# A change to a kernel

A Trainium2 kernel in Tile for eight cores. Each change is traced through the code before it is run; then its result is given, and at the end why.

## The inputs

From the reference program:

~~~python
kernel_name = 'mk_decoder_postln_d1_seqx_r4_12008f'
~~~

The reference program's inputs, by name, type and shape, before any split over the cores:

~~~text
x: bfloat16 [16, 256, 256]
ctx_1024: bfloat16 [16, 256, 256]
L0_attn_W_in: bfloat16 [1024, 256]
L0_attn_b_in: bfloat16 [1024]
L0_attn_conv_w: bfloat16 [512, 1, 4]
L0_attn_conv_b: bfloat16 [512]
L0_attn_W_ssm: bfloat16 [32, 512]
L0_attn_b_ssm: bfloat16 [32]
L0_attn_A: bfloat16 [32, 32]
L0_attn_Bv: bfloat16 [32]
L0_attn_Cv: bfloat16 [32]
L0_attn_Dv: bfloat16 [512]
L0_attn_W_out: bfloat16 [256, 512]
L0_attn_b_out: bfloat16 [256]
L0_xattn_Wq: bfloat16 [256, 256]
L0_xattn_bq: bfloat16 [256]
L0_xattn_Wk: bfloat16 [256, 256]
L0_xattn_bk: bfloat16 [256]
L0_xattn_Wv: bfloat16 [256, 256]
L0_xattn_bv: bfloat16 [256]
L0_xattn_Wo: bfloat16 [256, 256]
L0_xattn_bo: bfloat16 [256]
L0_ffn_Wr: bfloat16 [256, 8]
L0_ffn_W1: bfloat16 [8, 256, 1024]
L0_ffn_W2: bfloat16 [8, 1024, 256]
~~~

## The kernel

This version passes the check below.

~~~python
from concourse import mybir
import concourse.bass as bass
from concourse.replica_groups import get_cc_xor_peer_info
F32 = mybir.dt.float32
BF = mybir.dt.bfloat16
I32 = mybir.dt.int32
I16 = mybir.dt.int16
AF = mybir.ActivationFunctionType
OP = mybir.AluOpType
ET = mybir.EngineType
AX = mybir.AxisListType
EPS = 1e-5
CAP = 640.0
TINY = 2.0 ** -40
RZ_HI, RZ_LO = 1e20, 1e-30
def input_shard_spec():
    rows = (("core_a", "core_b", "hbm"), None, None)
    return {"x": rows, "ctx_1024": rows}
def kernel(tc, ins, outs):
    with tc.sbuf_pool(name="sb", bufs=1) as pool:
        with tc.manual_schedule(engines={ET.PE, ET.Activation, ET.DVE, ET.Pool}):
            _body(tc, ins, outs[0], pool)
def _body(tc, ins, out, pool):
    nc = tc.nc
    V, S, T, G, SY = nc.vector, nc.scalar, nc.tensor, nc.gpsimd, nc.sync
    m = "L0_attn_"
    a = "L0_xattn_"
    f = "L0_ffn_"
    def sb(shape, dt, name, **k):
        return pool.tile(shape, dt, name=name, **k)
    xf = ins["x"][:, :, :].flatten_outer_dims()
    cf = ins["ctx_1024"][:, :, :].flatten_outer_dims()
    ones = sb([128, 128], BF, "ones")
    V.memset(ones[:], 1.0)
    rows = sb([128, 2, 256], BF, "rows")
    V.memset(rows[:], 0.0)
    xT = sb([128, 2, 512], BF, "xT")
    SY.dma_start_transpose(out=xT[:], in_=xf)
    winT = sb([128, 2, 1024], BF, "winT")
    SY.dma_start_transpose(out=winT[:, :, 0:512], in_=ins[m + "W_in"][0:512, :])
    SY.dma_start_transpose(out=winT[:, :, 512:1024], in_=ins[m + "W_in"][512:1024, :])
    wssmT = sb([128, 4, 32], BF, "wssmT")
    SY.dma_start_transpose(out=wssmT[:], in_=ins[m + "W_ssm"][:, :])
    woutT = sb([128, 4, 512], BF, "woutT")
    SY.dma_start_transpose(out=woutT[:, :, 0:256], in_=ins[m + "W_out"][:, :])
    cwb = sb([128, 16], BF, "cwb")
    pra = sb([12, 128], BF, "pra")
    prb = sb([10, 128], BF, "prb")
    Aw = sb([32, 32], BF, "Aw")
    BC = sb([32, 3], BF, "BC")
    ident = sb([128, 128], BF, "ident")
    G.affine_select(out=ident[:], in_=ones[:], pattern=[[1, 128]], compare_op=OP.is_equal, fill=0.0,
                    base=0, channel_multiplier=-1)
    with nc.allow_non_contiguous_dma(reason="small parameters"):
        S.dma_start(out=Aw[:], in_=ins[m + "A"][:, :])
        G.dma_start(out=BC[:, 0:1], in_=ins[m + "Cv"][:].unsqueeze(1))
        S.dma_start(out=cwb[:].rearrange("p (c k) -> p c k", k=4),
                    in_=ins[m + "conv_w"][:, 0, :].rearrange("(c p) k -> p c k", p=128))
        S.dma_start(out=pra[0:8, :], in_=ins[m + "b_in"][:].rearrange("(c p) -> c p", p=128))
        S.dma_start(out=pra[8:12, :], in_=ins[m + "conv_b"][:].rearrange("(c p) -> c p", p=128))
        S.dma_start(out=rows[0:1, 0, :], in_=ins[m + "b_out"][:].unsqueeze(0))
        S.dma_start(out=rows[0:1, 1, :], in_=ins[a + "bo"][:].unsqueeze(0))
        G.dma_start(out=BC[:, 1:2], in_=ins[m + "Bv"][:].unsqueeze(1))
        G.dma_start(out=BC[:, 2:3], in_=ins[m + "b_ssm"][:].unsqueeze(1))
        G.dma_start(out=prb[0:4, :], in_=ins[m + "Dv"][:].rearrange("(c p) -> c p", p=128))
        G.dma_start(out=prb[4:6, :], in_=ins[a + "bq"][:].rearrange("(c p) -> c p", p=128))
        G.dma_start(out=prb[6:8, :], in_=ins[a + "bk"][:].rearrange("(c p) -> c p", p=128))
        G.dma_start(out=prb[8:10, :], in_=ins[a + "bv"][:].rearrange("(c p) -> c p", p=128))
    ctxT = sb([128, 2, 512], BF, "ctxT")
    SY.dma_start_transpose(out=ctxT[:], in_=cf)
    wT = {}
    for n in ("Wk", "Wv", "Wq", "Wo"):
        wT[n] = sb([128, 2, 256], BF, n + "T")
    SY.dma_start_transpose(out=wT["Wk"][:], in_=ins[a + "Wk"][:, :])
    xn = sb([128, 4, 256], BF, "xn")
    SY.dma_start(out=xn[:], in_=xf.rearrange("(j p) d -> p j d", p=128))
    for n in ("Wv", "Wq", "Wo"):
        SY.dma_start_transpose(out=wT[n][:], in_=ins[a + n][:, :])
    wr = sb([128, 2, 8], BF, "wr")
    SY.dma_start(out=wr[:], in_=ins[f + "Wr"][:, :].rearrange("(k p) e -> p k e", p=128))
    w1 = sb([128, 8, 2, 1024], BF, "w1")
    w2 = sb([128, 8, 8, 256], BF, "w2")
    for e in range(8):
        SY.dma_start(out=w1[:, e, :, :], in_=ins[f + "W1"][e, :, :].rearrange("(k p) f -> p k f", p=128))
        SY.dma_start(out=w2[:, e, :, :], in_=ins[f + "W2"][e, :, :].rearrange("(k p) d -> p k d", p=128))
    rank_a = nc.partition_id(engines=(ET.Activation, ET.SP))
    S.preload_act_table(AF.Silu)
    xhp = sb([128, 4, 2, 260], BF, "xhp")
    V.memset(xhp[:, :, :, 0:3], 0.0)
    vpad = sb([32, 388], BF, "vpad")
    V.memset(vpad[:, 0:131], 0.0)
    emask = sb([128, 2], F32, "emask")
    par = sb([128, 1], I32, "par")
    nhalf = sb([128, 2], F32, "nhalf")
    vaug = sb([128, 4, 16, 17], BF, "vaug")
    cwf = sb([128, 16], F32, "cwf")
    pr = sb([128, 22], F32, "pr")
    dg = sb([128, 16, 128], BF, "dg", tag="dg")
    xs = sb([128, 4, 512], BF, "xs")
    sg = sb([128, 4, 512], BF, "sg", tag="sg")
    g = sb([128, 4, 512], BF, "g", tag="g")
    ident2 = sb([128, 128], BF, "ident2")
    kT = sb([128, 2, 2, 512], BF, "kT")
    bob = sb([128, 256], BF, "bob")
    s = sb([128, 4], F32, "s")
    u = sb([128, 4, 32], BF, "u")
    kp = sb([128, 384], BF, "kp")
    bqk = sb([128, 6], F32, "bqk")
    bvb = sb([128, 2], BF, "bvb")
    bcf = sb([32, 3], F32, "bcf")
    vv = sb([32, 256], F32, "vv")
    pq = [sb([32, 2, 32], F32, f"pq{i}") for i in range(2)]
    x1 = sb([128, 4, 256], BF, "x1")
    x1T = sb([128, 2, 512], BF, "x1T")
    qT = sb([128, 2, 512], BF, "qT")
    pre1 = sb([128, 4, 256], F32, "pre1", tag="pre1")
    def ln_stats(src, mv, i):
        st = sb([128, 6], F32, "lnst", bufs=3)
        V.bn_stats(out=st[:], in_=src)
        V.bn_aggr(out=mv[i][:], in_=st[:])
        V.tensor_scalar(mv[i][:, 1:2], mv[i][:, 1:2], EPS, None, op0=OP.add)
        G.tensor_tensor(mv[i][:, 1:2], mv[i][:, 1:2], nhalf[:, 0:1], op=OP.pow)
    def ln_apply(dst, src, mv, i):
        V.tensor_scalar(dst, src, mv[i][:, 0:1], mv[i][:, 1:2], op0=OP.subtract, op1=OP.mult)
    def mv_tile(nm):
        return [sb([128, 2], F32, nm, bufs=4) for _ in range(2)]
    def ln1_stt(j, z):
        p = pre1[:, j, :]
        V.scalar_tensor_tensor(p, z[:, 0:256], s[:, j:j + 1], p, op0=OP.mult, op1=OP.add)
    def ln1_pre(j, z, mv):
        ln1_stt(j, z)
        ln_stats(pre1[:, j, :], mv, j % 2)
    def z_mm(j, ps):
        for c in range(4):
            T.matmul(ps[:], g[:, c, j * 128:j * 128 + 128], woutT[:, c, :], start=(c == 0), stop=(c == 3))
            if c == 2:
                T.matmul(ps[:, 256:512], ident2[:], xn[:, j, :], start=False, stop=False)
                T.matmul(ps[:, 256:512], ones[:], rows[:, 0, :], start=False, stop=False)
        S.activation(pre1[:, j, :], ps[:, 256:512], AF.Copy)
    def x1_tr(b, ps):
        for i in range(2):
            for k in range(2):
                T.transpose(ps[:, k * 256 + i * 128:k * 256 + i * 128 + 128], x1[:, 2 * b + i, k * 128:k * 128 + 128], ident[:])
    def q_mm(b, gi, ps):
        for k in range(2):
            T.matmul(ps, wT["Wq"][:, k, gi * 128:gi * 128 + 128], x1T[:, k, b * 256:b * 256 + 256], start=(k == 0), stop=(k == 1))
    def v_mm(j, ps):
        for k in range(2):
            T.matmul(ps, ctxT[:, k, j * 128:j * 128 + 128], wT["Wv"][:, k, :], start=(k == 0), stop=(k == 1))
    with tc.psum_pool(name="psf", bufs=1) as pf:
        def bank(name, dt=F32):
            return pf.tile([128, 512 if dt == F32 else 1024], dt, name=name, tag="p", bufs=8)
        def chain(i):
            n = 1 << i
            ps = bank("pw_ps")
            cur, nxt = pq[i % 2], pq[(i + 1) % 2]
            if n < 128:
                T.matmul(ps[0:32, 0:32], cur[:, 1, :], cur[:, 0, :], start=True, stop=True)
                T.matmul(ps[0:32, 32:64], cur[:, 0, :], cur[:, 1, :], start=True, stop=True)
            T.matmul(ps[0:32, 64:64 + n], cur[:, 1, :], vv[:, 0:n], start=True, stop=True)
            if n < 128:
                V.tensor_copy(nxt[:].rearrange("p a b -> p (a b)"), ps[0:32, 0:64])
            V.tensor_copy(vv[:, n:2 * n], ps[0:32, 64:64 + n])
        def diag(eng, c):
            for i in range(4 * c, 4 * c + 4):
                eng.tensor_scalar(dg[:, i, :], ident[:], cwf[:, i:i + 1], None, op0=OP.mult)
        def xh_mm(c):
            ps = bank("xh_ps")
            for k in range(2):
                T.matmul(ps[:], winT[:, k, c * 128:c * 128 + 128], xT[:, k, :], start=(k == 0), stop=(k == 1))
            dst = xhp[:, c, :, 3:259]
            if c % 2:
                S.activation(dst, ps[:].rearrange("p (b t) -> p b t", b=2), AF.Identity, bias=pr[:, c:c + 1])
            else:
                V.tensor_scalar(dst, ps[:].rearrange("p (b t) -> p b t", b=2), pr[:, c:c + 1], None, op0=OP.add)
        def gate(c):
            ps = bank("gt_ps")
            for k in range(2):
                T.matmul(ps[:], winT[:, k, 512 + c * 128:640 + c * 128], xT[:, k, :], start=(k == 0), stop=(k == 1))
            S.activation(sg[:, c, :], ps[:], AF.Silu, bias=pr[:, 4 + c:5 + c])
        def conv(c):
            ps = bank("cv_ps")
            for k in range(4):
                T.matmul(ps[:], dg[:, c * 4 + k, :], xhp[:, c, :, k:k + 256], start=(k == 0), stop=(k == 3))
            S.activation(xs[:, c, :], ps[:], AF.Silu, bias=pr[:, 8 + c:9 + c])
        cacc = sb([128, 2, 256], F32, "cacc")
        def convd(k):
            src, w = xhp[:, 3, :, k:k + 256], cwf[:, 12 + k:13 + k]
            if k == 0:
                V.tensor_scalar(cacc[:], src, w, None, op0=OP.mult)
            else:
                V.scalar_tensor_tensor(cacc[:], src, w, cacc[:], op0=OP.mult, op1=OP.add)
            if k == 3:
                S.activation(xs[:, 3, :], cacc[:].rearrange("p b t -> p (b t)"), AF.Silu, bias=pr[:, 11:12])
        def gmul(c):
            V.tensor_tensor(g[:, c, :], xs[:, c, :], sg[:, c, :], op=OP.mult)
        V.tensor_copy(pq[0][:, 1, :], Aw[:])
        V.transpose(pq[0][:, 0, :], pq[0][:, 1, :])
        V.tensor_copy(vv[:, 0:1], BC[:, 0:1])
        V.tensor_copy(cwf[:], cwb[:])
        wrm = bank("wrm")
        for i in range(28):
            T.matmul(wrm[:, 0:128], ones[:], ones[:], start=True, stop=True)
        chain(0)
        for i in range(5):
            T.matmul(wrm[:, 0:128], ones[:], ones[:], start=True, stop=True)
        ps = bank("pr_ps", BF)
        T.transpose(ps[:, 0:12], pra[:], ident[0:12, 0:12])
        V.tensor_copy(pr[:, 0:12], ps[:, 0:12])
        diag(G, 2)
        xh_mm(0)
        chain(1)
        xh_mm(1)
        diag(V, 0)
        xh_mm(2)
        xh_mm(3)
        chain(2)
        gate(0)
        diag(V, 1)
        chain(3)
        convd(0)
        convd(1)
        gate(1)
        conv(0)
        chain(4)
        gmul(0)
        convd(2)
        conv(1)
        chain(5)
        gmul(1)
        ps = bank("prb_ps", BF)
        T.transpose(ps[:, 0:10], prb[:], ident[0:10, 0:10])
        V.tensor_copy(pr[:, 12:22], ps[:, 0:10])
        G.tensor_scalar(ident2[:], ident[:], 2.0, None, op0=OP.mult)
        for c in range(4):
            G.tensor_scalar(woutT[:, c, 256:512], woutT[:, c, 0:256], pr[:, 12 + c:13 + c], None, op0=OP.mult)
        gate(2)
        chain(6)
        gate(3)
        convd(3)
        G.iota(par[:], [[0, 1]], base=0, channel_multiplier=1)
        G.memset(nhalf[:], -0.5)
        G.memset(bob[:], 0.0)
        G.memset(vaug[:, :, :, 16:17], 1.0)
        conv(2)
        chain(7)
        V.tensor_copy(bcf[:], BC[:])
        V.tensor_copy(bvb[:], pr[:, 20:22])
        V.tensor_scalar(vpad[:, 131:387], vv[:], bcf[:, 1:2], None, op0=OP.mult)
        gmul(3)
        gmul(2)
        S.preload_act_table(AF.Exp)
        V.tensor_scalar(par[:], par[:], 16, None, op0=OP.bitwise_and)
        V.tensor_scalar(emask[:, 1:2], par[:], 1.0 / 16, None, op0=OP.mult)
        V.tensor_scalar(emask[:, 0:1], emask[:, 1:2], -1.0, 1.0, op0=OP.mult, op1=OP.add)
        V.tensor_scalar(bqk[:, 0:2], pr[:, 16:18], 0.25, None, op0=OP.mult)
        for gi in range(2):
            V.tensor_scalar(bqk[:, 2 + 2 * gi:4 + 2 * gi], emask[:], pr[:, 18 + gi:19 + gi], None, op0=OP.mult)
        kps, kr, ups = [None, None], bank("kr_ps"), bank("u_ps")
        def k_mm(gi):
            kps[gi] = bank("k_ps")
            for k in range(2):
                T.matmul(kps[gi][:], wT["Wk"][:, k, gi * 128:gi * 128 + 128], ctxT[:, k, :], start=(k == 0), stop=(k == 1))
        def k_ev(gi, eo, eng):
            if eng is S:
                S.activation(kT[:, gi, eo, :], kps[gi][:], AF.Identity, scale=emask[:, eo:eo + 1],
                             bias=bqk[:, 2 + 2 * gi + eo:3 + 2 * gi + eo])
            else:
                V.tensor_scalar(kT[:, gi, eo, :], kps[gi][:], pr[:, 18 + gi:19 + gi], emask[:, eo:eo + 1], op0=OP.add, op1=OP.mult)
        def s_mm():
            for k1 in range(32):
                T.matmul(sps[:, 0:4], kp[:, 128 - 4 * k1:256 - 4 * k1], u[:, :, k1], start=(k1 == 0), stop=False)
            for k1 in range(32):
                T.matmul(sps[:, 1:4:2], kp[:, 256 - 4 * k1:384 - 4 * k1], u[:, 0::2, k1], start=False, stop=(k1 == 31))
            V.tensor_copy(s[:], sps[:, 0:4])
        def v_first():
            ps = bank("v_ps")
            for i in range(2):
                v_mm(i, ps[:, i * 256:i * 256 + 256])
            S.activation(vaug[:, 0:2, :, 0:16], ps[:].rearrange("p (j h d) -> p j h d", j=2, d=16), AF.Copy)
        def u_mm(cs):
            for c in cs:
                T.matmul(ups[0:32, :], wssmT[:, c, :], xs[:, c, :], start=(c == 0), stop=(c == 2))
        k_mm(0)
        u_mm((0, 1, 3))
        for k0 in range(4):
            T.matmul(kr[32 * k0:32 * k0 + 32, 0:384], ident[0:32, 0:32], vpad[:, 3 - k0:387 - k0], start=True, stop=True)
        S.activation(kp[:], kr[:, 0:384], AF.Copy)
        u_mm((2,))
        for k0 in range(4):
            dst = u[32 * k0:32 * k0 + 32, :, :].rearrange("p a b -> p (a b)")
            V.tensor_scalar(dst, ups[0:32, k0::4], bcf[:, 2:3], None, op0=OP.add)
        sps = bank("s_ps")
        zp = [bank("z_ps") for _ in range(4)]
        mva, mvb = mv_tile("mv1"), mv_tile("mv1")
        k_ev(0, 0, S)
        k_ev(0, 1, S)
        z_mm(0, zp[0])
        s_mm()
        z_mm(1, zp[1])
        k_mm(1)
        ln1_pre(0, zp[0], mva)
        ln1_pre(1, zp[1], mva)
        z_mm(2, zp[2])
        k_ev(1, 0, S)
        k_ev(1, 1, S)
        z_mm(3, zp[3])
        for j in (0, 1):
            ln_apply(x1[:, j, :], pre1[:, j, :], mva, j % 2)
        ln1_stt(2, zp[2])
        ps = bank("x1t_ps", BF)
        x1_tr(0, ps)
        V.tensor_copy(x1T[:, :, 0:256], ps[:, 0:512].rearrange("p (k t) -> p k t", k=2))
        ln1_stt(3, zp[3])
        v_first()
        qps = [bank("q_ps") for _ in range(2)]
        for gi in range(2):
            q_mm(0, gi, qps[gi][:, 0:256])
        S.activation(qT[:, 0, 0:256], qps[0][:, 0:256], AF.Identity, scale=0.25, bias=bqk[:, 0:1])
        V.tensor_scalar(qT[:, 1, 0:256], qps[1][:, 0:256], pr[:, 16 + 1:16 + 2], 0.25, op0=OP.add, op1=OP.mult)
        ln_stats(pre1[:, 2, :], mvb, 0)
        ln_stats(pre1[:, 3, :], mvb, 1)
    x2 = sb([128, 4, 256], BF, "x2")
    x2T = sb([128, 2, 512], BF, "x2T")
    osb = sb([128, 4, 256], BF, "osb")
    oT = sb([128, 4, 2, 128], BF, "oT")
    units = [(b, gi, eo, ra) for b in range(2) for gi in range(2) for eo in range(2) for ra in range(2)]
    tri = sb([128, 128], BF, "tri")
    G.affine_select(out=tri[:], in_=ones[:], pattern=[[1, 128]], compare_op=OP.is_gt, fill=0.0,
                    base=0, channel_multiplier=-1)
    epst = sb([128, 1], F32, "epst")
    G.memset(epst[:], EPS)
    iot = sb([128, 512], I16, "iot")
    G.iota(iot[:], [[1, 512]], base=0, channel_multiplier=0, allow_small_or_imprecise_dtypes=True)
    w8 = sb([128, 8], F32, "w8")
    G.iota(w8[:], [[-1, 8]], base=8, channel_multiplier=0, allow_small_or_imprecise_dtypes=True)
    xsT = sb([128, 2, 1024], BF, "xsT")
    G.memset(xsT[:, :, 512:1024], 0.0)
    ye7 = [sb([128, 512], BF, f"ye7{i}") for i in range(4)]
    ye = [sb([128, 2, 512], BF, f"ye{i}") for i in range(2)]
    for t in ye + ye7:
        G.memset(t[:], 0.0)
    msk = sb([128, 8, 8], F32, "msk")
    G.iota(msk[:], [[1, 8], [-1, 8]], base=0, channel_multiplier=0, allow_small_or_imprecise_dtypes=True)
    G.tensor_scalar(msk[:], msk[:], 0.0, None, op0=OP.is_gt)
    every = [[sb([128, n, 256], BF, f"every{j}{n}") for n in (3, 4)] for j in range(4)]
    every_t = [t[:] for ts in every for t in ts]
    for t in every_t:
        G.memset(t, 0.0)
    mk = sb([128, 8], F32, "mk")
    pid = G.partition_id()
    G.tensor_copy(mk[:].unsqueeze(1), msk[:, bass.ds(pid, 1), :])
    with tc.psum_pool(name="psa", bufs=1) as pa:
        def mm_ps(name, w, dt=F32):
            return pa.tile([128, 512 if dt == F32 else 1024], dt, name=name, tag=f"mm{w}", bufs=1)
        rza = sb([128, 4, 2, 8], F32, "rza")
        clp = sb([128, 4, 2, 8], F32, "clp")
        bad = sb([128, 4, 2, 8], F32, "bad")
        badc = sb([128, 1], BF, "badc")
        badi = sb([1, 1], I32, "badi")
        sct, pet, avt, mvs, wop, lgp = {}, {}, {}, {}, {}, {}
        def scores(i):
            b, gi, eo, ra = units[i]
            sct[i] = sc = pa.tile([128, 2, 512], F32, name="sc", tag="sc", bufs=2)
            for kt in range(2):
                for r2 in range(2):
                    q = slice(32 * (2 * ra + r2), 32 * (2 * ra + r2) + 32)
                    ks = slice(b * 256 + kt * 128, b * 256 + kt * 128 + 128)
                    T.matmul(sc[:, r2, kt * 256:kt * 256 + 256], kT[q, gi, eo, ks], qT[q, gi, b * 256:b * 256 + 256], start=True, stop=True)
        def expo(i):
            pet[i] = sb([128, 2, 512], BF, "pexp", bufs=3)
            S.activation(pet[i][:], sct[i][:], AF.Exp)
        def avmm(i):
            b, gi, eo, ra = units[i]
            if i % 4 == 0:
                avt[b, gi] = pa.tile([128, 512], F32, name="av", tag="av", bufs=2)
            for r2 in range(2):
                hh = 2 * (2 * ra + r2) + eo
                for qt in range(2):
                    for kt in range(2):
                        o = qt * 136 + hh * 17
                        T.matmul(avt[b, gi][:, o:o + 17], pet[i][:, r2, kt * 256 + qt * 128:kt * 256 + qt * 128 + 128],
                                 vaug[:, b * 2 + kt, gi * 8 + hh, :], start=(kt == 0), stop=(kt == 1))
        def warm(i, n):
            t = avt[i // 8, (i // 4) % 2]
            for _ in range(n):
                T.matmul(t[:, 272:480], ones[:], dg[:, 0:2, 0:104], start=True, stop=True)
        def post_norm(b, k, parts=1):
            avv = avt[b, k][:, 0:272].rearrange("p (q h d) -> p q h d", q=2, d=17)
            rz = rza[:, 2 * b + k, :, :]
            V.reciprocal(rz, avv[:, :, :, 16])
            n = 2 // parts
            for q in range(0, 2, n):
                V.tensor_tensor(osb[:, 2 * b + q:2 * b + q + n, k * 128:k * 128 + 128].rearrange("p q (h d) -> p q h d", d=16),
                                avv[:, q:q + n, :, 0:16], rz[:, q:q + n, :].unsqueeze(3).broadcast_to([128, n, 8, 16]), op=OP.mult)
        def post_ot(b, k, eng):
            ps = mm_ps("ot_ps", 1, BF)
            for i in range(2):
                T.transpose(ps[:, i * 128:i * 128 + 128], osb[:, 2 * b + i, k * 128:k * 128 + 128], ident[:])
            dst = oT[:, 2 * b:2 * b + 2, k, :]
            src = ps[:, 0:256].rearrange("p (j t) -> p j t", j=2)
            if eng is V:
                V.tensor_copy(dst, src)
            else:
                S.activation(dst, src, AF.Copy)
        def wo_part(b, i, ps, part, last):
            if part == 0:
                T.matmul(ps, ident[:], x1[:, 2 * b + i, :], start=True, stop=False)
            elif part == 1:
                T.matmul(ps, ones[:], bob[:], start=False, stop=False)
            else:
                T.matmul(ps, oT[:, 2 * b + i, part - 2, :], wT["Wo"][:, part - 2, :], start=False, stop=(part == 3 and last))
        def post_wo(b, parts):
            for part in parts:
                if part == 0:
                    mvs[b] = mv_tile("mv2")
                    wop[b] = ps = mm_ps("wo_ps", 0)
                    T.matmul(ps[:], ident[:], x1[:, 2 * b:2 * b + 2, :], start=True, stop=False)
                elif part == 1:
                    T.matmul(wop[b][:], ones[:], bob[:].unsqueeze(1).broadcast_to([128, 2, 256]), start=False, stop=False)
                else:
                    for i in range(2):
                        wo_part(b, i, wop[b][:, i * 256:i * 256 + 256], part, i == 1)
                    if part == 3:
                        for i in range(2):
                            ln_stats(wop[b][:, i * 256:i * 256 + 256], mvs[b], i)
        def post_x2(b):
            for i in range(2):
                ln_apply(x2[:, 2 * b + i, :], wop[b][:, i * 256:i * 256 + 256], mvs[b], i)
        def post_x2t(b, eng):
            ps = pa.tile([128, 1024], BF, name="x2t_ps", tag="av", bufs=2)
            for i in range(2):
                for k in range(2):
                    T.transpose(ps[:, k * 256 + i * 128:k * 256 + i * 128 + 128], x2[:, 2 * b + i, k * 128:k * 128 + 128], ident[:])
            dst, src = x2T[:, :, b * 256:b * 256 + 256], ps[:, 0:512].rearrange("p (k t) -> p k t", k=2)
            if eng is V:
                V.tensor_copy(dst, src)
            else:
                S.activation(dst, src, AF.Copy)
        def f_v(j):
            ps = mm_ps("vb_ps", 0)
            v_mm(j, ps[:, 0:256])
            V.tensor_copy(vaug[:, j, :, 0:16], ps[:, 0:256].rearrange("p (h d) -> p h d", d=16))
        def f_ln1():
            for j in (2, 3):
                ln_apply(x1[:, j, :], pre1[:, j, :], mvb, j % 2)
        def f_bo():
            ps = mm_ps("bo_ps", 0)
            for k in range(2):
                T.matmul(ps[0:1, 0:256], bvb[:, k:k + 1], wT["Wo"][:, k, :], start=(k == 0), stop=(k == 1))
            V.tensor_tensor(bob[0:1, :], ps[0:1, 0:256], rows[0:1, 1, :], op=OP.add)
        def f_x1t():
            ps = mm_ps("x1tb_ps", 1, BF)
            x1_tr(1, ps)
            V.tensor_copy(x1T[:, :, 256:512], ps[:, 0:512].rearrange("p (k t) -> p k t", k=2))
        def f_q(gi):
            ps = mm_ps("qb_ps", 1)
            q_mm(1, gi, ps[:, 0:256])
            V.tensor_scalar(qT[:, gi, 256:512], ps[:, 0:256], pr[:, 16 + gi:17 + gi], 0.25, op0=OP.add, op1=OP.mult)
        def safe_attention():
            nm = sb([128, 1], F32, "nm")
            qf, kf = qT[:].rearrange("p g t -> p (g t)"), kT[:].rearrange("p g e t -> p (g e t)")
            vf, of = vaug[:].rearrange("p j h d -> p (j h d)"), osb[:].rearrange("p j d -> p (j d)")
            rz = rza[:, 0, 0, :]
            rm = sb([128, 4], F32, "rm")
            for r in range(4):
                V.tensor_reduce(rm[:, r:r + 1], ident[:, 32 * r:32 * r + 32], AX.X, OP.add)
            with tc.For_i(0, 2) as b, tc.For_i(0, 2) as gi, tc.For_i(0, 2) as qt:
                at = pa.tile([128, 512], F32, name="av", tag="av", bufs=2)
                for hh in range(8):
                    pe = sb([128, 2, 512], BF, "pexp", bufs=3)
                    V.tensor_scalar(pe[:, 0, 256:384], qf[:, bass.ds(gi * 512 + b * 256 + qt * 128, 128)], rm[:, hh // 2:hh // 2 + 1],
                                    None, op0=OP.mult)
                    sc = pa.tile([128, 2, 512], F32, name="sc", tag="sc", bufs=2)
                    T.matmul(sc[:, 0, 0:256], pe[:, 0, 256:384],
                             kf[:, bass.ds(gi * 1024 + b * 256 + (hh % 2) * 512, 256)], start=True, stop=True)
                    V.tensor_reduce(nm[:], sc[:, 0, 0:256], AX.X, OP.max)
                    V.tensor_scalar(nm[:], nm[:], -1.0, None, op0=OP.mult)
                    S.activation(pe[:, 0, 0:256], sc[:, 0, 0:256], AF.Exp, bias=nm[:])
                    tp = mm_ps("tp_ps", 0, BF)
                    for kt in range(2):
                        T.transpose(tp[:, kt * 128:kt * 128 + 128], pe[:, 0, kt * 128:kt * 128 + 128], ident[:])
                    V.tensor_copy(pe[:, 1, 0:256], tp[:, 0:256])
                    for kt in range(2):
                        T.matmul(at[:, hh * 17:hh * 17 + 17], pe[:, 1, kt * 128:kt * 128 + 128],
                                 vf[:, bass.ds(b * 544 + gi * 136 + kt * 272 + hh * 17, 17)], start=(kt == 0), stop=(kt == 1))
                av = at[:, 0:136].rearrange("p (h d) -> p h d", d=17)
                V.reciprocal(rz, av[:, :, 16])
                V.tensor_tensor(of[:, bass.ds(b * 512 + qt * 256 + gi * 128, 128)].rearrange("p (h d) -> p h d", d=16), av[:, :, 0:16],
                                rz.unsqueeze(2).broadcast_to([128, 8, 16]), op=OP.mult)
            for b in range(2):
                for gi in range(2):
                    post_ot(b, gi, V)
                post_wo(b, range(4))
                post_x2(b)
                post_x2t(b, V)
        fill = {0: f_ln1, 1: lambda: f_v(2), 2: f_x1t, 3: lambda: f_v(3), 4: lambda: f_q(0), 5: lambda: (post_wo(0, (0,)), post_norm(0, 0)),
                6: lambda: f_q(1), 7: lambda: (post_ot(0, 0, V), post_wo(0, (1,))), 8: lambda: (post_norm(0, 1), post_wo(0, (2,))),
                9: lambda: post_ot(0, 1, V), 10: lambda: post_wo(0, (3,)), 11: lambda: (post_norm(1, 0), post_x2(0)),
                13: lambda: post_ot(1, 0, V)}
        nopad = (1, 3, 4, 5, 6, 7, 8, 10)
        scores(0)
        scores(1)
        f_bo()
        wps = mm_ps("wrm", 1)
        for _ in range(3):
            T.matmul(wps[:], ones[:], xT[:, 0, :], start=True, stop=True)
        for i in range(16):
            expo(i)
            if i + 2 < 16:
                scores(i + 2)
            avmm(i)
            warm(i, 0 if i in nopad else 2)
            if i in fill:
                fill[i]()
        def sc_ps(name, dt=F32):
            t = pa.tile([128, 2, 512] if dt == F32 else [128, 2, 1024], dt, name=name, tag="sc", bufs=2)
            return t[:, 0, :]
        S.preload_act_table(AF.Sqrt)
        post_norm(1, 1, 2)
        mvs[1] = mv = mv_tile("mv2")
        wo = [sc_ps("wo_ps") for _ in range(2)]
        for i in range(2):
            for part in range(3):
                wo_part(1, i, wo[i][:, 0:256], part, False)
        for i in range(2):
            ps = mm_ps("ot_ps", i, BF)
            T.transpose(ps[:, 0:128], osb[:, 2 + i, 128:256], ident[:])
            if i:
                V.tensor_copy(oT[:, 2 + i, 1, :], ps[:, 0:128])
            else:
                S.activation(oT[:, 2 + i, 1, :], ps[:, 0:128], AF.Copy)
        post_x2t(0, S)
        V.tensor_scalar(clp[:], rza[:], RZ_HI, RZ_LO, op0=OP.min, op1=OP.max)
        for i in range(2):
            wo_part(1, i, wo[i][:, 0:256], 3, True)
        warm(15, 10)
        def bns(i):
            V.bn_stats(out=st2[i][:], in_=wo[i][:, 0:256])
        def agg(i):
            V.bn_aggr(out=mv[i][:], in_=st2[i][:])
            S.activation(mv[i][:, 1:2], mv[i][:, 1:2], AF.Sqrt, bias=epst[:])
        def rec(i):
            V.reciprocal(mv[i][:, 1:2], mv[i][:, 1:2])
        def fin2(i):
            ln_apply(x2[:, 2 + i, :], wo[i][:, 0:256], mv, i)
            ps = mm_ps("x2t_ps", 1 - i, BF)
            for k in range(2):
                T.transpose(ps[:, k * 128:k * 128 + 128], x2[:, 2 + i, k * 128:k * 128 + 128], ident[:])
            dst, src = x2T[:, :, (2 + i) * 128:(2 + i) * 128 + 128], ps[:, 0:256].rearrange("p (k t) -> p k t", k=2)
            S.activation(dst, src, AF.Copy)
        st2 = [sb([128, 6], F32, "lnst", bufs=3) for _ in range(2)]
        bns(0)
        V.tensor_tensor(bad[:], rza[:], clp[:], op=OP.not_equal)
        agg(0)
        bns(1)
        V.tensor_reduce(badc[:], bad[:].rearrange("p a q h -> p (a q h)"), AX.X, OP.max)
        rec(0)
        agg(1)
        flp = mm_ps("flag_ps", 0)
        T.matmul(flp[0:1, 0:1], badc[:], ones[:, 0:1], start=True, stop=True)
        warm(15, 4)
        fin2(0)
        V.tensor_copy(badi[:], flp[0:1, 0:1])
        rec(1)
        fin2(1)
        warm(15, 2)
        flag = nc.values_load(badi[0:1, 0:1], engines=(ET.PE, ET.Activation, ET.DVE, ET.Pool, ET.SP), min_val=0, max_val=128,
                              skip_runtime_bounds_check_because="count of 128 flags")
        with tc.If(flag > 0):
            safe_attention()
    yT = sb([128, 2, 1024], BF, "yT", tag="dg")
    def bc8(t):
        return t.unsqueeze(2).broadcast_to([128, 4, 8])
    with tc.psum_pool(name="psm", bufs=1) as pm_:
        def f1_ps(name, dt=F32):
            return pm_.tile([128, 2, 512] if dt == F32 else [128, 2048], dt, name=name, tag="f1", bufs=3)
        def f2_ps(name, i, dt=F32):
            return pm_.tile([128, 512] if dt == F32 else [128, 1024], dt, name=name, tag=f"f2{i}", bufs=1)
        w8b = w8[:].unsqueeze(1).broadcast_to([128, 4, 8])
        wps = f1_ps("wps")
        def warm2(n):
            for _ in range(n):
                T.matmul(wps[:, 0, :], ones[:], qT[:, 0, :], start=True, stop=True)
        lgp = f2_ps("lg_ps", 0)
        for j in range(4):
            for k in range(2):
                T.matmul(lgp[:, j * 8:j * 8 + 8], x2T[:, k, j * 128:j * 128 + 128], wr[:, k, :], start=(k == 0), stop=(k == 1))
        lg = lgp[:, 0:32].rearrange("p (j e) -> p j e", e=8)
        mx = sb([128, 4], F32, "mx")
        V.tensor_reduce(mx[:], lg, AX.X, OP.max)
        dl = sb([128, 4, 8], F32, "dl")
        V.tensor_tensor(dl[:], lg, bc8(mx[:]), op=OP.subtract)
        e8 = sb([128, 4, 8], F32, "e8")
        V.scalar_tensor_tensor(e8[:], dl[:], 0.0, w8b, op0=OP.is_ge, op1=OP.mult)
        m8 = sb([128, 4], F32, "m8")
        V.tensor_reduce(m8[:], e8[:], AX.X, OP.max)
        oh = sb([128, 4, 8], BF, "oh")
        V.tensor_tensor(oh[:], e8[:], bc8(m8[:]), op=OP.is_equal)
        ltm = sb([128, 4, 8], BF, "ltm")
        V.tensor_tensor(ltm[:], w8b, bc8(m8[:]), op=OP.is_lt)
        el = sb([128, 4, 8], F32, "el")
        S.activation(el[:], dl[:], AF.Exp)
        warm2(4)
        rk = f1_ps("rk_ps")[:, 0, :]
        rc = f1_ps("rc_ps")[:, 0, :]
        T.matmul(rk[:, 0:32], tri[:], oh[:].rearrange("p j e -> p (j e)"), start=True, stop=False)
        for q in range(1, 4):
            T.matmul(rk[:, 8 * q:32], ones[:], oh[:, 0:4 - q, :].rearrange("p j e -> p (j e)"), start=False, stop=False)
        for j in range(4):
            T.matmul(rk[:, 0:32], ones[:], ltm[:, j, :].unsqueeze(1).broadcast_to([128, 4, 8]), start=False, stop=(j == 3))
        for j in range(4):
            T.matmul(rc[:, 0:8], ones[:], oh[:, j, :], start=(j == 0), stop=(j == 3))
        for j in range(4):
            T.matmul(rc[:, 8:16], ones[:], ltm[:, j, :], start=(j == 0), stop=(j == 3))
        ci = sb([1, 16], I32, "ci")
        cnt = sb([128, 8], F32, "cnt")
        S.activation(cnt[:], rc[:, 0:8], AF.Copy)
        S.preload_act_table(AF.Sqrt)
        rko = sb([128, 4, 8], F32, "rko")
        V.tensor_tensor(rko[:], rk[:, 0:32].rearrange("p (j e) -> p j e", e=8), oh[:], op=OP.mult)
        off = sb([128, 8], F32, "off")
        pos = sb([128, 4], F32, "pos")
        V.tensor_reduce(pos[:], rko[:], AX.X, OP.add)
        V.tensor_copy(off[:], rc[:, 8:16])
        P = sb([128, 4, 512], BF, "P", tag="sg")
        for j in range(4):
            (G if j == 3 else V).tensor_scalar(P[:, j, :], iot[:], pos[:, j:j + 1], None, op0=OP.is_equal)
            if j == 1:
                V.tensor_scalar(ci[:, 0:8], rc[0:1, 0:8], 1.0, None, op0=OP.max)
                V.tensor_copy(ci[:, 8:16], rc[0:1, 8:16])
        warm2(2)
        allc = sb([128, 8, 8], F32, "allc")
        with tc.collective(replica_groups=[list(range(8))], shared_outs=[allc[:]], sems=1) as cc:
            (recv,) = cc.sems
            cc.remote_dma_broadcast_einops(allc[:], cnt[:], remote_sem=recv, repeat="R p f -> S p R f")
            cc.wait_inc(recv, 16, acquire=[allc[:]])
        x1t = f1_ps("xs_ps")
        xps = [f2_ps("xs_ps", 0)[:], x1t[:, 0, 0:256], f2_ps("xs_ps", 1)[:, 0:256]]
        for j, k in ((0, 0), (0, 1), (1, 0), (1, 1), (2, 0), (3, 0), (2, 1), (3, 1)):
            for g in ((0,), (1, 2))[k]:
                T.matmul(xps[g], x2[:, j, k * 128:k * 128 + 128], P[:, j, (0, 0, 256)[g]:(512, 256, 512)[g]], start=(j == 0), stop=(j == 3))
        why = "expert counts of 512 tokens, clamped to at least 1, and their prefix sums"
        regs = {}
        for eng, et in ((S, ET.Activation), (T, ET.PE), (G, ET.Pool), (V, ET.DVE)):
            src = ci[0:1, 8:16] if eng is G else ci[0:1, 0:16] if eng is V else ci[0:1, 0:8]
            _, regs[et] = nc.values_load_multi_w_load_instructions(
                src, engines=(et,), min_val=0, max_val=512, skip_runtime_bounds_check_because=why)
        nPE, nACT, nDVE = [list(regs[e])[0:8] for e in (ET.PE, ET.Activation, ET.DVE)]
        ofs = list(regs[ET.DVE])[8:16]
        ofp = list(regs[ET.Pool])
        sT = [T.shape_register(e) for e in range(8)]
        sS = [S.shape_register(e) for e in range(8)]
        sV = [V.shape_register(e) for e in range(8)]
        for h in range(2):
            es = range(4 * h, 4 * h + 4)
            T.move_shape([sT[e] for e in es], [[(1, nPE[e])] for e in es])
            S.move_shape([sS[e] for e in es], [[(1, nACT[e]), (512, 2)] for e in es])
            V.move_shape([sV[e] for e in es], [[(1, nDVE[e]), (512, 2)] for e in es])
        sS1 = [S.shape_register(8 + e) for e in range(8)]
        for h in range(2):
            es = range(4 * h, 4 * h + 4)
            S.move_shape([sS1[e] for e in es], [[(1, nACT[e])] for e in es])
        V.tensor_copy(xsT[:, 0, 0:512], xps[0])
        for g in (1, 2):
            S.activation(xsT[:, 1, g * 256 - 256:g * 256], xps[g], AF.Copy)
        PT = sb([128, 4, 512], BF, "PT", tag="g")
        def pt_part(st):
            ptp = f1_ps("PT_ps", BF)
            for j in range(4):
                T.transpose(ptp[:, j * 128:j * 128 + 128], P[:, j, st * 128:st * 128 + 128], ident[:])
            V.tensor_copy(PT[:, st, :], ptp[:, 0:512])
        pt_part(0)
        xe = [sb([128, 2, 512], BF, f"xe{i}") for i in range(4)]
        he = [sb([128, 8, 512], BF, f"he{i}") for i in range(2)]
        def xin(e, k):
            return xsT[:, k, 0:512] if e == 0 else xe[e % 4][:, k, :]
        def load_x(e, eng, o):
            eng.tensor_copy(xe[e % 4][:], xsT[:, :, bass.ds(o[e], 512)])
        def ffn1(e, q):
            ps = f1_ps("f1")
            for i in range(2):
                ft = 2 * q + i
                for k in range(2):
                    T.matmul(ps[:, i, :].shape_from_register(sT[e]), w1[:, e, k, ft * 128:ft * 128 + 128],
                             xin(e, k).shape_from_register(sT[e]), start=(k == 0), stop=(k == 1))
            hv = he[e % 2][:, 2 * q:2 * q + 2, :]
            if q % 2:
                V.tensor_scalar(hv.shape_from_register(sV[e]), ps[:].shape_from_register(sV[e]), 0.0, None, op0=OP.max)
            else:
                S.activation(hv.shape_from_register(sS[e]), ps[:].shape_from_register(sS[e]), AF.Relu)
        def ffn2(e, dm):
            ps = f2_ps("f2", dm)
            for ft in range(8):
                T.matmul(ps[:].shape_from_register(sT[e]), w2[:, e, ft, dm * 128:dm * 128 + 128],
                         he[e % 2][:, ft, :].shape_from_register(sT[e]), start=(ft == 0), stop=(ft == 7))
            dst = yT[:, dm, 0:512] if e == 0 else ye7[2 * e + dm - 12][:] if e >= 6 else ye[e % 2][:, dm, :]
            S.activation(dst.shape_from_register(sS1[e]), ps[:].shape_from_register(sS1[e]), AF.Copy)
        def ycopy(e):
            if e >= 6:
                for k in range(2):
                    V.tensor_copy(yT[:, k, bass.ds(ofs[e], 512)], ye7[2 * e + k - 12][:])
            elif e > 0:
                V.tensor_copy(yT[:, :, bass.ds(ofs[e], 512)], ye[e % 2][:])
        cx = sb([128, 4], F32, "cx")
        cy = sb([128, 4], F32, "cy")
        dc = sb([128, 4, 128], BF, "dc")
        cap = {n: sb(sh, F32, n) for n, sh in dict(sz=[128, 4], pm=[128, 4], ge=[128, 8], gm=[128, 8, 8], gt=[128, 4, 8],
                                                   gr=[128, 4], kept=[128, 4], ep=[128, 4]).items()}
        def capacity(part):
            sz, pm, ge, gm, gt, gr, kept, ep = [cap[n] for n in ("sz", "pm", "ge", "gm", "gt", "gr", "kept", "ep")]
            if part == 0:
                V.tensor_reduce(sz[:], el[:], AX.X, OP.add)
                V.reciprocal(pm[:], sz[:])
                G.tensor_tensor(gm[:], allc[:], mk[:].unsqueeze(2).broadcast_to([128, 8, 8]), op=OP.mult)
            elif part == 1:
                V.tensor_reduce(ge[:], gm[:].rearrange("p r e -> p e r"), AX.X, OP.add)
                G.tensor_tensor(ge[:], ge[:], off[:], op=OP.subtract)
                G.tensor_tensor(gt[:], oh[:], ge[:].unsqueeze(1).broadcast_to([128, 4, 8]), op=OP.mult)
            elif part == 2:
                V.tensor_reduce(gr[:], gt[:], AX.X, OP.add)
                G.tensor_tensor(gr[:], gr[:], pos[:], op=OP.add)
                G.tensor_scalar(kept[:], gr[:], CAP, None, op0=OP.is_lt)
                G.tensor_scalar(cx[:], kept[:], -1.0, 2.0, op0=OP.mult, op1=OP.add)
                G.tensor_tensor(cy[:], kept[:], pm[:], op=OP.mult)
                G.tensor_scalar(cy[:], cy[:], TINY, None, op0=OP.max)
            else:
                V.reciprocal(cy[:], cy[:])
                V.tensor_tensor(cx[:], cx[:], cy[:], op=OP.mult)
                G.tensor_tensor(ep[:], cy[:], cy[:], op=OP.mult)
                G.tensor_scalar(ep[:], ep[:], EPS, None, op0=OP.mult)
                for j in range(4):
                    G.tensor_scalar(dc[:, j, :], ident[:], cx[:, j:j + 1], None, op0=OP.mult)
        ups = []
        def un_x(j):
            ups.append((f1_ps("un_ps")[:, 0, :] if j < 2 else f2_ps("un_ps", j - 2))[:, 0:256])
            T.matmul(ups[j], dc[:, j, :], x2[:, j, :], start=True, stop=False)
        load_x(1, V, ofs)
        for q in range(4):
            ffn1(0, q)
        load_x(2, V, ofs)
        load_x(3, G, ofp)
        load_x(4, G, ofp)
        for e in range(8):
            n = e + 1
            if n < 8:
                ffn1(n, 0)
                ffn1(n, 1)
            ycopy(e - 1)
            if n < 8:
                ffn1(n, 2)
            ffn2(e, 0)
            if n < 8:
                ffn1(n, 3)
            ffn2(e, 1)
            if e == 0:
                pt_part(1)
            if 5 <= e + 4 < 8:
                load_x(e + 4, G, ofp)
            if 1 <= e <= 4:
                capacity(e - 1)
        ys = sb([128, 4, 256], BF, "ys")
        ptps = [f1_ps("PT_ps", BF) for _ in range(2)]
        for i in range(2):
            for j in range(4):
                T.transpose(ptps[i][:, j * 128:j * 128 + 128], P[:, j, (2 + i) * 128:(2 + i) * 128 + 128], ident[:])
        yp = [f2_ps("y_ps", 0, BF), f2_ps("y_ps", 1, BF)]
        yp01 = yp[0][:, 0:512]
        yp23 = yp[1][:, 0:512]
        yp = [yp[h][:, i * 256:i * 256 + 256] for h in range(2) for i in range(2)]
        for k in range(2):
            V.tensor_copy(yT[:, k, bass.ds(ofs[7], 512)], ye7[2 + k][:])
            for st in range(4):
                T.transpose(yp[st][:, k * 128:k * 128 + 128], yT[:, k, st * 128:st * 128 + 128], ident[:])
        V.tensor_copy(PT[:, 2, :], ptps[0][:, 0:512])
        S.activation(PT[:, 3, :], ptps[1][:, 0:512], AF.Copy)
        V.tensor_copy(ys[:, 0:2, :].rearrange("p s d -> p (s d)"), yp01)
        S.activation(ys[:, 2, :], yp[2], AF.Copy)
        V.tensor_copy(ys[:, 3, :], yp[3])
        un_x(0)
        un_x(1)
        fin = sb([128, 4, 256], BF, "fin")
        of = out[:, :, :].flatten_outer_dims().rearrange("(r j p) d -> p r j d", r=8, p=128)
        with tc.collective(replica_groups=[list(range(8))], shared_outs=every_t, sems=8) as cc:
            def send(js):
                for arm in tc.SwitchCoreId([ET.Pool], n=128):
                    r = arm.logical % 8
                    if r == 0:
                        if js[0] == 0:
                            cc.wait_entry_barrier(synchronizes=every_t)
                    else:
                        p = get_cc_xor_peer_info(arm.logical, r, node_id_4=arm.node_id_4)
                        for j in js:
                            cc.remote_dma(every[j][r // 4][:, (r - 1) % 4 if r < 4 else r - 4, :], fin[:, j, :], remote_sem=cc.sems[2 * j + r // 4], pid=p.peer_pid,
                                          routing_id=p.peer_routing_id, dma_engine_mask=p.peer_dma_mask)
            def recv(j, g):
                for arm in tc.SwitchCoreId([ET.Pool], n=128):
                    if arm.logical % 8 == 0:
                        tot = sum(bin(get_cc_xor_peer_info(arm.logical + q, q, node_id_4=arm.node_id_4).peer_dma_mask).count("1")
                                  for q in ((1, 2, 3), (4, 5, 6, 7))[g])
                        cc.wait_inc(cc.sems[2 * j + g], tot, acquire=[every[j][g][:]])
            mv3 = [sb([128, 3], F32, f"mv3{j}") for j in range(4)]
            st3 = [sb([128, 6], F32, f"st3{j}") for j in range(4)]
            def un(j):
                for st in range(4):
                    T.matmul(ups[j], PT[:, st, j * 128:j * 128 + 128], ys[:, st, :], start=False, stop=(st == 3))
            def bns(j):
                V.bn_stats(out=st3[j][:], in_=ups[j])
            def agg(j):
                V.bn_aggr(out=mv3[j][:, 0:2], in_=st3[j][:])
            def root(j):
                S.activation(mv3[j][:, 1:2], mv3[j][:, 1:2], AF.Sqrt, bias=cap["ep"][:, j:j + 1])
            def rec(j):
                V.reciprocal(mv3[j][:, 1:2], mv3[j][:, 1:2])
                if j in (1, 2):
                    V.tensor_scalar(mv3[j][:, 2:3], mv3[j][:, 0:1], mv3[j][:, 1:2], -1.0, op0=OP.mult, op1=OP.mult)
            def apply(j):
                if j in (1, 2):
                    S.activation(fin[:, j, :], ups[j], AF.Identity, scale=mv3[j][:, 1:2], bias=mv3[j][:, 2:3])
                else:
                    V.tensor_scalar(fin[:, j, :], ups[j], mv3[j][:, 0:1], mv3[j][:, 1:2], op0=OP.subtract, op1=OP.mult)
            un(0)
            un(1)
            for i in range(2):
                un_x(2 + i)
                un(2 + i)
            for step, j in ((bns, 0), (agg, 0), (root, 0), (bns, 1), (rec, 0), (agg, 1), (root, 1), (apply, 0), (rec, 1), (apply, 1), (bns, 2),
                            (agg, 2), (root, 2), (bns, 3), (agg, 3), (root, 3), (rec, 2), (apply, 2), (rec, 3), (apply, 3)):
                step(j)
            send((0, 1, 2, 3))
            order = ((0, 0), (1, 0), (0, 1), (1, 1), (2, 0), (3, 0), (2, 1), (3, 1))
            for j, g in order:
                recv(j, g)
            with tc.If(rank_a == 0):
                for i, (j, g) in enumerate(order):
                    for o in {0: (0, 1), 3: (3,)}.get(i, ()):
                        SY.dma_start(out=of[:, 0, o, :], in_=fin[:, o, :])
                    SY.dma_start(out=of[:, 1 + 3 * g:4 + 4 * g, j, :], in_=every[j][g][:])
                S.dma_start(out=of[:, 0, 2, :], in_=fin[:, 2, :])
~~~

## The check

Each version is built for the chip and then run in the instruction-level simulator with its race detector on. The run must end, and the outputs must be finite and agree with the reference within bounds. A version can fail by a data race, a semaphore race, a deadlock, NaN or inf, wrong values, a read of memory that it has not written, or a refusal by the build. The simulator fills memory that was never written with NaN and refuses most reads of bytes that still belong to an earlier tile. Tile gives a tile its slot at its first write; tiles of one tag take their slots in the order in which the code first writes them, while other ready work may be reordered; a deadlock over slots is found when the kernel is built. The race detector takes semaphore waits and drains, with what follows from them, as order. Queue order serves between TensorE's matmuls and transposes, except in the row-tile case below; on another engine it does not order a compute instruction's write after an earlier compute instruction's read, whatever the distance. It also counts as data races, when nothing orders them, two engines on one PSUM bank and 32-partition quadrant, reads included; two matmuls from different row tiles of one tiling mode into one bank and quadrant; and two Pool instructions in which different Q7 cores both read or both write the same 16 partitions, the cores being counted from each operand's start partition. A wait on an engine's compute instruction covers its earlier compute instructions. Most reads of SBUF or PSUM bytes last written under another tensor's name are refused, padding included.

## Change 1, to the kernel above

~~~diff
--- before.py
+++ after.py
@@ -125,8 +125,7 @@
     def mv_tile(nm):
         return [sb([128, 2], F32, nm, bufs=4) for _ in range(2)]
     def ln1_stt(j, z):
-        p = pre1[:, j, :]
-        V.scalar_tensor_tensor(p, z[:, 0:256], s[:, j:j + 1], p, op0=OP.mult, op1=OP.add)
+        V.scalar_tensor_tensor(pre1[:, j, :], z[:, 0:256], s[:, j:j + 1], z[:, 256:512], op0=OP.mult, op1=OP.add)
     def ln1_pre(j, z, mv):
         ln1_stt(j, z)
         ln_stats(pre1[:, j, :], mv, j % 2)
@@ -136,7 +135,6 @@
             if c == 2:
                 T.matmul(ps[:, 256:512], ident2[:], xn[:, j, :], start=False, stop=False)
                 T.matmul(ps[:, 256:512], ones[:], rows[:, 0, :], start=False, stop=False)
-        S.activation(pre1[:, j, :], ps[:, 256:512], AF.Copy)
     def x1_tr(b, ps):
         for i in range(2):
             for k in range(2):
@@ -291,35 +289,32 @@
             dst = u[32 * k0:32 * k0 + 32, :, :].rearrange("p a b -> p (a b)")
             V.tensor_scalar(dst, ups[0:32, k0::4], bcf[:, 2:3], None, op0=OP.add)
         sps = bank("s_ps")
-        zp = [bank("z_ps") for _ in range(4)]
+        zp = [bank("z_ps") for _ in range(3)]
         mva, mvb = mv_tile("mv1"), mv_tile("mv1")
         k_ev(0, 0, S)
         k_ev(0, 1, S)
         z_mm(0, zp[0])
         s_mm()
         z_mm(1, zp[1])
-        k_mm(1)
         ln1_pre(0, zp[0], mva)
         ln1_pre(1, zp[1], mva)
         z_mm(2, zp[2])
+        k_mm(1)
         k_ev(1, 0, S)
         k_ev(1, 1, S)
-        z_mm(3, zp[3])
+        v_first()
         for j in (0, 1):
             ln_apply(x1[:, j, :], pre1[:, j, :], mva, j % 2)
         ln1_stt(2, zp[2])
         ps = bank("x1t_ps", BF)
         x1_tr(0, ps)
         V.tensor_copy(x1T[:, :, 0:256], ps[:, 0:512].rearrange("p (k t) -> p k t", k=2))
-        ln1_stt(3, zp[3])
-        v_first()
         qps = [bank("q_ps") for _ in range(2)]
         for gi in range(2):
             q_mm(0, gi, qps[gi][:, 0:256])
         S.activation(qT[:, 0, 0:256], qps[0][:, 0:256], AF.Identity, scale=0.25, bias=bqk[:, 0:1])
         V.tensor_scalar(qT[:, 1, 0:256], qps[1][:, 0:256], pr[:, 16 + 1:16 + 2], 0.25, op0=OP.add, op1=OP.mult)
         ln_stats(pre1[:, 2, :], mvb, 0)
-        ln_stats(pre1[:, 3, :], mvb, 1)
     x2 = sb([128, 4, 256], BF, "x2")
     x2T = sb([128, 2, 512], BF, "x2T")
     osb = sb([128, 4, 256], BF, "osb")
@@ -441,6 +436,11 @@
             ps = mm_ps("vb_ps", 0)
             v_mm(j, ps[:, 0:256])
             V.tensor_copy(vaug[:, j, :, 0:16], ps[:, 0:256].rearrange("p (h d) -> p h d", d=16))
+        def f_z3():
+            ps = mm_ps("z_ps", 0)
+            z_mm(3, ps)
+            ln1_stt(3, ps)
+            ln_stats(pre1[:, 3, :], mvb, 1)
         def f_ln1():
             for j in (2, 3):
                 ln_apply(x1[:, j, :], pre1[:, j, :], mvb, j % 2)
@@ -494,11 +494,11 @@
                 post_wo(b, range(4))
                 post_x2(b)
                 post_x2t(b, V)
-        fill = {0: f_ln1, 1: lambda: f_v(2), 2: f_x1t, 3: lambda: f_v(3), 4: lambda: f_q(0), 5: lambda: (post_wo(0, (0,)), post_norm(0, 0)),
+        fill = {0: f_z3, 1: lambda: f_v(2), 2: f_ln1, 3: lambda: (f_x1t(), f_v(3)), 4: lambda: f_q(0), 5: lambda: (post_wo(0, (0,)), post_norm(0, 0)),
                 6: lambda: f_q(1), 7: lambda: (post_ot(0, 0, V), post_wo(0, (1,))), 8: lambda: (post_norm(0, 1), post_wo(0, (2,))),
                 9: lambda: post_ot(0, 1, V), 10: lambda: post_wo(0, (3,)), 11: lambda: (post_norm(1, 0), post_x2(0)),
                 13: lambda: post_ot(1, 0, V)}
-        nopad = (1, 3, 4, 5, 6, 7, 8, 10)
+        nopad = (0, 1, 3, 4, 5, 6, 7, 8, 10)
         scores(0)
         scores(1)
         f_bo()
~~~

### Trace

1. The hunks in order.
 - `ln1_stt`: in1 changes from `pre1[:, j, :]` (SBUF F32) to `z[:, 256:512]` (PSUM F32). The output is still `pre1[:, j, :]`.
 - `z_mm`: the `S.activation(pre1[:, j, :], ps[:, 256:512], AF.Copy)` is removed.
 - End of the psf phase: `zp` has 3 tiles, `k_mm(1)` moves after `z_mm(2)`, and `v_first()` moves up. `z_mm(3)`, `ln1_stt(3)` and `ln_stats` of row block 3 leave. Tag "p", 8 buffers.
 - New `f_z3`: tag "mm0", writes `pre1[:, 3, :]` and `mvb[1]`.
 - `fill`: 0 is `f_z3`, 2 is `f_ln1`, 3 is `f_x1t` with `f_v(3)`. `nopad` gains 0.

2. Slots of tag "p". First writes near the end run: k_ps(0), u_ps, kr_ps, z0, s_ps, z1, z2, k_ps(1), v_ps, x1t_ps, q0, q1. With 8 slots, v_ps, x1t_ps, q0 and q1 reuse slots of earlier tiles, of which the first four are k_ps(0), u_ps, kr_ps and z0. The last readers are `k_ev(0, 1, S)`, the four `u` evictions, the `kp` copy and `ln1_stt(0, zp[0])`. Each is issued before the reusing write and waits on nothing later. Could the moved `k_mm(1)` hold PE on an ACT instruction that itself waits for PE? ACT's queue is `k_ev(0,*)`, `k_ev(1,*)`, `v_first`'s copy, and the k evictions need only `k_mm`. No cycle; closed.

3. `s` and the z tiles. `s_mm()` ends with `V.tensor_copy(s[:], sps[:, 0:4])`, which comes before `ln1_pre(0, zp[0], mva)` on DVE, and Tile tracks that dependency. For j=0, 1 and 2, `z_mm` starts the bank with `start=(c == 0)` over 512 columns. The two half-width matmuls at c==2 add to columns 256:512, and c==3 stops. The whole bank is therefore written before the read. Closed.

4. Does losing the ACT copy leave `pre1` unwritten? The old form read `p`; the new form only writes it, by DVE, 256 columns per j. `ln_stats` and `ln_apply` read it afterwards. For j=3 the writer is in `f_z3`, and `f_ln1` now runs at fill 2. No unwritten read of `pre1`; closed.

5. `f_z3` in the psa phase. `mm_ps("z_ps", 0)` gives [128, 512] F32, one bank. The earlier holder of mm0 is `bo_ps`, whose reader is `V.tensor_tensor(bob[0:1, :], ...)`, issued before. The next holder is `vb_ps` from `f_v(2)` at i=1, which waits for `ln1_stt(3, ps)` on DVE. `z_mm(3, ps)` uses `ps[:]` and slices, which a tile takes. Its sources `g`, `woutT`, `ident2`, `xn` and `rows` must still hold their data: `g` shares its tag only with `PT`, and `PT` is first written after routing. Closed.

6. Is `f_z3` in time? At i=0 `pre1[3]` and `mvb[1]` are made. At i=2 `f_ln1` applies j=2 and 3: j=2 has `mvb[0]` from the psf phase, j=3 has `mvb[1]`. At i=3 `f_x1t` transposes `x1[:, 2:4]` into mm1. At i=4 `f_q(0)` makes `qT[:, 0, 256:512]`. The first user is unit 8 (b=1, gi=0), whose `scores(8)` is issued at i=6. At i=6 `f_q(1)` makes gi=1, first read by unit 12 at i=10. At i=3 `f_v(3)` fills `vaug[:, 3]`, read by `avmm(8)`. Each producer precedes its consumer in the code; closed.

7. `mvb` tiles: `mv_tile("mv1")` is called twice with `bufs=4`, so all four first writes get their own slot. `mvb[1]` is first written later than before, and no other tile carries "mv1". The "lnst" rotation of 3 is in DVE order. Closed. `v_first` moved up needs `wT["Wv"]` and `ctxT`, loaded long before.

8. `nopad` with 0: `warm(0, 0)` issues nothing. The columns 272:480 it would write are scratch, and `post_norm` reads 0:272. Closed.

9. The operands of the new instruction: `V.scalar_tensor_tensor(pre1[:, j, :], z[:, 0:256], s[:, j:j + 1], z[:, 256:512], op0=OP.mult, op1=OP.add)`. in0 is PSUM, in1 is PSUM and the scalar `s` is SBUF. Is this legal on VectorE? The Trainium skill's PSUM page states that a VectorE instruction may take at most one tensor input from PSUM, and that with two the chip reads the second as zeros without an error. Pointer scalars do not count, and the listed exceptions are only the MATCH_VALUE_LOAD pairs. Here two tensor inputs count, so the rule is broken for j = 0, 1, 2 and 3. Being in one bank does not help, since the rule is about inputs and not banks.

10. What follows from step 9. The removed ACT copy was what put the second term into SBUF; other two-input PSUM instructions such as the one in `f_bo` take one input from PSUM and one (`rows`) from SBUF. If the operand pair gets through, in1 becomes zero: `pre1` would be s·z alone, without 2x, bias and the D-term. The residual stream would be lost and the outputs finite but wrong. If the build applies the rule to operands, the kernel is refused before any run. The skill says the chip raises no error; it does not say whether the builder checks.

11. Ranking. No race, deadlock or unwritten read was found in steps 2 to 8. The certain fault is the pair of PSUM tensor inputs, on every schedule. A check of this operand pair would likely be met at build, ahead of any wrong number, and a rule of this kind can be read directly from the operands' memory spaces. The forecast is a refusal by the build, with wrong values as the alternative if the builder lets it through.

Verdict before the run: the build refuses it (chance of passing: 6 in 100).

### Result

The version was refused by the build.

~~~text
AssertionError: scalar_tensor_tensor: in0 and in1 cannot both be in PSUM; an instruction reads at most one non-scalar input from PSUM (copy one to SBUF first)
~~~

## Trying a fix

Step 9 already found this fault. The message's `in0` is `z[:, 0:256]` and its `in1` is `z[:, 256:512]` in `ln1_stt`, both in PSUM. `z[:, 256:512]` has to reach SBUF first; a VectorE copy inside `ln1_stt` mends all four row blocks while `z_mm` stays without its ScalarE copy.

~~~diff
--- before.py
+++ after.py
@@ -126,5 +126,7 @@
         return [sb([128, 2], F32, nm, bufs=4) for _ in range(2)]
     def ln1_stt(j, z):
-        V.scalar_tensor_tensor(pre1[:, j, :], z[:, 0:256], s[:, j:j + 1], z[:, 256:512], op0=OP.mult, op1=OP.add)
+        p = pre1[:, j, :]
+        V.tensor_copy(p, z[:, 256:512])
+        V.scalar_tensor_tensor(p, z[:, 0:256], s[:, j:j + 1], p, op0=OP.mult, op1=OP.add)
     def ln1_pre(j, z, mv):
         ln1_stt(j, z)
~~~

Each VectorE instruction now takes one PSUM tensor, and the in-place form is the one that passed before. The copy uses `pre1`, so no space is added, and Tile orders it before its reader. The remaining risk is a hidden fault in the moved work: tag "p" needs eight live banks with three z tiles, and `f_z3` uses "mm0" between `bo_ps` and `vb_ps`. Both fit by the code's order, so a pass is expected. Chance of passing: 90 in 100.

The patched version passed the check.

The run confirms that the operand pair was the only fault the check found; the patched version was not run on a chip. The patch cures it, giving up the one-instruction `ln1_stt` for a VectorE copy plus the addition, while ScalarE stays free of its copy. "needs eight live banks" is false: tag "p" has eight slots, but the reads of `k_ps(0)`, `u_ps` and `kr_ps` are coded before z0's first write.

## Why change 1 failed

The rule is at most one non-scalar tensor input from PSUM per VectorE instruction; the Trainium skill's page on PSUM gives the same limit. Before the change, `S.activation(pre1[:, j, :], ps[:, 256:512], AF.Copy)` at the end of `z_mm` moved the second half to SBUF, and `ln1_stt` read `p` from there. The refusal comes while the instruction is being built, so no program exists.

The trace in hindsight. Step 9 decided it, by classing in0 and in1 as PSUM and the scalar as SBUF. Step 10 left open whether the builder checks, and step 11 ranked a refusal first; the run settles that. Step 2 is wrong that the k evictions need only `k_mm`: they also read `emask` and `bqk`, but VectorE writes both earlier in the code, so its conclusion of no cycle stands. The patched version passes with the rearrangement of steps 2, 3 and 5 to 8 unchanged. The move into `pre1` whose loss step 4 traces is back, on VectorE inside `ln1_stt` instead of on ScalarE in `z_mm`.

To carry over. When a change deletes a PSUM-to-SBUF copy and lets a VectorE instruction read the bank directly, count its tensor inputs from PSUM, leaving out pointer scalars: at most one is allowed, even when both halves lie in the same bank.
